# A change to a kernel

A Trainium2 kernel in raw Bass. Each change is traced through the code before it is run; then its result is given, and at the end why.

## The inputs

From the reference program:

~~~python
kernel_name = 'mk_dlrm_tower_d1_rec_r8_2b36f3'
~~~

The reference program's inputs, by name, type and shape:

~~~text
dense_ctx: float32 [2048, 16]
ids: int32 [2048, 16]
tbl_0: float32 [1250, 256]
tbl_1: float32 [12500, 256]
tbl_2: float32 [1000, 256]
tbl_3: float32 [12500, 256]
tbl_4: float32 [1250, 256]
tbl_5: float32 [1250, 256]
tbl_6: float32 [12500, 256]
tbl_7: float32 [12500, 256]
tbl_8: float32 [1000, 256]
tbl_9: float32 [12500, 256]
tbl_10: float32 [1250, 256]
tbl_11: float32 [12500, 256]
tbl_12: float32 [1250, 256]
tbl_13: float32 [12500, 256]
tbl_14: float32 [1000, 256]
tbl_15: float32 [1000, 256]
W_top1: float32 [64, 512]
b_top1: float32 [512]
W_top2: float32 [512, 256]
b_top2: float32 [256]
W_top3: float32 [256, 1]
L0_rec_Ws: float32 [3, 16, 256]
L0_rec_bs: float32 [3, 16]
~~~

## The kernel

This version passes the check below.

~~~python
from contextlib import ExitStack
import numpy as np
import concourse.bass as bass
from concourse import mybir
FP32 = mybir.dt.float32
INT32 = mybir.dt.int32
UINT32 = mybir.dt.uint32
ALU = mybir.AluOpType
ACT = mybir.ActivationFunctionType
AX = mybir.AxisListType
VOCABS = [1250, 12500, 1000, 12500, 1250, 1250, 12500, 12500, 1000, 12500, 1250, 12500, 1250, 12500, 1000, 1000]
P = 128
BATCH = 2048
F = 16
E = 256
LAYERS = 3
EC = E // P
ROWS = P // F
TILES = BATCH // ROWS
QUAD = 4
QUADS = TILES // QUAD
GROUP = 16
SLOTS = GROUP // QUAD
GROUPS = TILES // GROUP
BLOCKS = QUAD * EC * ROWS
WRAP = F + F // 2
SHIFTS = F // 2
PAIRS = SHIFTS * F + F // 2
PAIR_TILES = 2
HALVES = QUAD // PAIR_TILES
LAG1 = SLOTS + 3
LAG2 = 3 * SLOTS + 2
DENSE = 16
HID1, HID2 = 512, 256
COLS = ROWS * GROUP
H1 = HID1 // P
H2 = HID2 // P
RELUS0 = QUAD + 1
POOL_BLOCKS = {q: 8 if q < LAG1 + 1 or q > QUADS - SLOTS else 4 for q in [*range(1, LAG2 + 1), *range(QUADS - SLOTS + 1, QUADS)]}
VECTOR_QUADS = ((58, 61), (51, 53, 55, 57, 59, 62))
def others(k, q):
    return q - len([v for v in VECTOR_QUADS[k] if v < q]) if isinstance(q, int) else q
def pool_blocks(g, j):
    return POOL_BLOCKS.get(g * SLOTS + j, 0) if isinstance(g, int) else 0
def on_vector(k, q):
    return isinstance(q, int) and q in VECTOR_QUADS[k]
def at_least(eng, sem, value):
    if not isinstance(value, int) or value > 0:
        eng.wait_ge(sem, value)
def through(n):
    return min(n, GROUPS) if isinstance(n, int) else n
def exists(n, count):
    return not isinstance(n, int) or 0 <= n < count
def build(nc, tables, ids_t, id_top, id_base, w_cols, biases, ident, block_ones, own_field, ones,
          unpack_sel, dense_t, w_top1, b_top1, w_top2, b_top2, w_top3, y_out):
    ctx = ExitStack()
    with ctx:
        def sb(name, shape, dt=FP32):
            return ctx.enter_context(nc.sbuf_tensor(name, shape, dt))
        def ps(name, shape):
            return ctx.enter_context(nc.psum_tensor(name, shape, FP32))
        def sem(name):
            return ctx.enter_context(nc.semaphore(name))
        emb = sb("emb", [P, SLOTS, QUAD * E])
        emb_t = sb("emb_t", [P, SLOTS, BLOCKS * WRAP])
        prods = sb("prods", [P, 2, QUAD, EC * ROWS * PAIRS])
        relu0 = sb("relu0", [P, QUAD, PAIRS - F])
        own0 = sb("own0", [P, GROUP, F])
        own_sum0 = sb("own_sum0", [P, GROUP])
        proj = sb("proj", [P, TILES, 2, F])
        outer = sb("outer", [P, 2, 2, QUAD, F * F])
        z_all = sb("z_all", [P, LAYERS, TILES])
        z_diag = sb("z_diag", [P, 2, GROUP * F])
        z_rep = sb("z_rep", [P, 2, GROUP * F])
        ids_sb = sb("ids_sb", [P, TILES], INT32)
        rows_sb = sb("rows_sb", [P, TILES], INT32)
        rows_now = sb("rows_now", [P, GROUP], UINT32)
        id_lim = sb("id_lim", [P, 2], INT32)
        id_lim_f = sb("id_lim_f", [P, 2])
        w_sb = sb("w_sb", [P, LAYERS, EC, 2, 2 * F])
        bias_sb = sb("bias_sb", [P, LAYERS])
        ident_sb = sb("ident_sb", [P, P])
        ones_sb = sb("ones_sb", [P, P])
        own_sb = sb("own_sb", [P, F])
        unpack_sb = sb("unpack_sb", [P, LAYERS, ROWS, LAYERS * F])
        h0 = sb("h0", [LAYERS * F + DENSE, BATCH])
        w1_sb = sb("w1_sb", [LAYERS * F + DENSE, HID1])
        w2_sb = sb("w2_sb", [P, H1, HID2])
        w3_sb = sb("w3_sb", [P, H2])
        b_rows = sb("b_rows", [1, HID1 + HID2])
        one_row = sb("one_row", [1, 2 * COLS])
        h1 = sb("h1", [P, HID1 // P * COLS])
        h2 = sb("h2", [P, HID2 // P * COLS])
        y_sb = sb("y_sb", [1, BATCH])
        turn_ps = ps("turn_ps", [P, 2, QUAD * E])
        sum_ps = ps("sum_ps", [P, HALVES, 512])
        proj_ps = ps("proj_ps", [P, 512])
        rep_ps = ps("rep_ps", [P, 512])
        ids_in = sem("ids_in")
        consts_in = sem("consts_in")
        top_in = sem("top_in")
        dve_setup = sem("dve_setup")
        rows_ready = sem("rows_ready")
        rows_copied = sem("rows_copied")
        gathered = [sem(f"gathered{j}") for j in range(SLOTS)]
        turned = sem("turned")
        emb_t_ready = sem("emb_t_ready")
        prods_dve = sem("prods_dve")
        squares_ready = sem("squares_ready")
        prods_pool = sem("prods_pool")
        sums_done = sem("sums_done")
        relu0_ready = sem("relu0_ready")
        own_sum_ready = sem("own_sum_ready")
        proj_done = sem("proj_done")
        proj_ready = sem("proj_ready")
        z0_ready = sem("z0_ready")
        z_ready = [None, sem("z_ready1"), sem("z_ready2")]
        diag_ready = [sem(f"diag_ready{k}") for k in range(2)]
        rep_done = [sem(f"rep_done{k}") for k in range(2)]
        rep_ready = [sem(f"rep_ready{k}") for k in range(2)]
        outer_ready = [sem(f"outer_ready{k}") for k in range(2)]
        outer_vector = [sem(f"outer_vector{k}") for k in range(2)]
        relu_vector = [sem(f"relu_vector{k}") for k in range(2)]
        z_vector = [sem(f"z_vector{k}") for k in range(2)]
        unpacked = sem("unpacked")
        h0_ready = sem("h0_ready")
        h1_done = sem("h1_done")
        h1_ready = sem("h1_ready")
        h2_done = sem("h2_done")
        h2_ready = sem("h2_ready")
        y_done = sem("y_done")
        y_ready = sem("y_ready")
        y_stored = sem("y_stored")
        N_CONSTS = 6
        N_TOP = 7
        LAST = GROUPS - 1
        TOP_GROUPS = GROUPS - 4
        LOOP_FROM = 6
        def made(g, j):
            return 2 * (g * SLOTS + j + 1)
        def made_pool(g, j):
            return 2 * len([q for q in POOL_BLOCKS if q <= g * SLOTS + j])
        def before(g, j, by):
            return g + (j - by) // SLOTS, (j - by) % SLOTS
        def multiply(eng, j, b0, b1, own, done):
            x = emb_t[:, j, :].rearrange("p (n w) -> p n w", w=WRAP)[:, b0:b1, :]
            out = prods[:, j % 2, :, :].rearrange("p t (n k) -> p (t n) k", k=PAIRS)[:, b0:b1, :]
            step = [list(d) for d in x.ap]
            shifted = bass.AP(x.tensor, x.offset + 1, [step[0], step[1], [1, SHIFTS - 1], [1, F]])
            same = own[:, b0:b1, :]
            every = same[:, :, 0:F].rearrange("p n (u f) -> p n u f", u=1).broadcast_to([P, b1 - b0, SHIFTS - 1, F])
            eng.tensor_tensor(out[:, :, F:SHIFTS * F].rearrange("p n (s f) -> p n s f", f=F), every, shifted,
                              ALU.mult).then_inc(done, 1)
            eng.tensor_tensor(out[:, :, SHIFTS * F:], same[:, :, 0:F // 2], x[:, :, F // 2:F], ALU.mult).then_inc(done, 1)
        def quad_waits(eng, g, j):
            eng.wait_ge(emb_t_ready, 2 * (g * SLOTS + j + 1))
            at_least(eng, sums_done, HALVES * (g * SLOTS + j - 1))
        def outer_product(eng, k, g, j, out, done):
            q = g * SLOTS + j
            y = proj[:, bass.ds(q * QUAD, QUAD), k, :]
            y = y.rearrange("p t (f u) -> p t f u", u=1).broadcast_to([P, QUAD, F, F])
            z = z_rep[:, k, j * QUAD * F:(j + 1) * QUAD * F].rearrange("p (t u f) -> p t u f", u=1, f=F)
            z = z.broadcast_to([P, QUAD, F, F])
            eng.tensor_tensor(out.rearrange("p t (f g) -> p t f g", g=F), y, z, ALU.mult).then_inc(done, 1)
        def spread(eng, k, g):
            if exists(g, GROUPS):
                if k == 0:
                    eng.wait_ge(z0_ready, g + 1)
                else:
                    eng.wait_ge(z_ready[1], others(0, (g + 1) * SLOTS) * QUAD)
                    if isinstance(g, int):
                        at_least(eng, z_vector[0], (g + 1) * SLOTS - others(0, (g + 1) * SLOTS))
                at_least(eng, rep_ready[k], g)
                z = z_all[:, k, bass.ds(g * GROUP, GROUP)].rearrange("p (t u) -> p t u", u=1).broadcast_to([P, GROUP, F])
                m = own_sb[:].rearrange("p (u f) -> p u f", u=1).broadcast_to([P, GROUP, F])
                eng.tensor_tensor(z_diag[:, k, :].rearrange("p (t f) -> p t f", f=F), z, m, ALU.mult).then_inc(diag_ready[k], 1)
        def by_row(x, g, groups=1):
            return x.rearrange("p (r t) -> p r t", r=ROWS)[:, :, bass.ds(g * GROUP, groups * GROUP)]
        PAIR_COLS = 2 * COLS
        pair_h1 = prods[:, 1, 0, 0:H1 * PAIR_COLS]
        pair_h2 = prods[:, 1, 1, 0:H2 * PAIR_COLS]
        pair_features_ps = turn_ps[0:LAYERS * F, 1, 0:PAIR_COLS]
        pair_h1_ps = turn_ps[:, 0, :]
        pair_h2_ps = sum_ps[:, 0, :]
        pair_y_ps = sum_ps[0:1, 1, 0:PAIR_COLS]
        block = ctx.enter_context(nc.Block())
        @block.sync
        def _(sp):
            sp.dma_start(ids_sb[:], ids_t).then_inc(ids_in, 16)
            sp.dma_start(id_lim[:, 0:1], id_top).then_inc(ids_in, 16)
            sp.dma_start(id_lim[:, 1:2], id_base).then_inc(ids_in, 16)
            sp.dma_start(ident_sb[:], ident).then_inc(consts_in, 16)
            sp.dma_start(w_sb[:], w_cols).then_inc(consts_in, 16)
            sp.dma_start(bias_sb[:], biases).then_inc(consts_in, 16)
            sp.dma_start(ones_sb[:], block_ones).then_inc(consts_in, 16)
            sp.dma_start(own_sb[:], own_field).then_inc(consts_in, 16)
            sp.dma_start(unpack_sb[:], unpack_sel).then_inc(consts_in, 16)
            sp.dma_start(h0[LAYERS * F:, :], dense_t).then_inc(top_in, 16)
            sp.dma_start(w1_sb[:], w_top1).then_inc(top_in, 16)
            sp.dma_start(b_rows[:, 0:HID1], b_top1).then_inc(top_in, 16)
            sp.dma_start(w2_sb[:], w_top2).then_inc(top_in, 16)
            sp.dma_start(b_rows[:, HID1:], b_top2).then_inc(top_in, 16)
            sp.dma_start(w3_sb[:], w_top3).then_inc(top_in, 16)
            sp.dma_start(one_row[:], ones).then_inc(top_in, 16)
            sp.wait_ge(y_ready, TOP_GROUPS + 2)
            sp.dma_start(y_out, y_sb[:]).then_inc(y_stored, 16)
            sp.wait_ge(y_stored, 16)
        @block.gpsimd
        def _(pool):
            pool.wait_ge(rows_ready, 1)
            def take_rows(g, j):
                if exists(g, GROUPS):
                    q = g * SLOTS + j
                    at_least(pool, turned, q - SLOTS + 1)
                    at_least(pool, gathered[j], g * QUAD * 16)
                    nc.gpsimd.tensor_copy(rows_now[:, j * QUAD:(j + 1) * QUAD],
                                          rows_sb[:, bass.ds(q * QUAD, QUAD)].bitcast(UINT32)).then_inc(rows_copied, 1)
            def rows_taken(g, j):
                if exists(g, GROUPS):
                    pool.wait_ge(rows_copied, g * SLOTS + j + 1)
            def gather(g, j):
                if exists(g, GROUPS):
                    for i in range(QUAD):
                        nc.gpsimd.indirect_dma_start(
                            out=emb[:, j, i * E:(i + 1) * E], out_offset=None, in_=tables,
                            in_offset=bass.IndirectOffsetOnAxis(ap=rows_now[:, j * QUAD + i:j * QUAD + i + 1], axis=0),
                        ).then_inc(gathered[j], 16)
            def products(g, j):
                if exists(g, GROUPS) and pool_blocks(g, j):
                    quad_waits(pool, g, j)
                    multiply(nc.gpsimd, j, BLOCKS - pool_blocks(g, j), BLOCKS, emb_t[:, j, :].rearrange("p (n w) -> p n w", w=WRAP), prods_pool)
            def outer_products(k, g, j):
                if exists(g, GROUPS) and not on_vector(k, g * SLOTS + j):
                    n = others(k, g * SLOTS + j)
                    pool.wait_ge(rep_ready[k], g + 1)
                    at_least(pool, z_ready[k + 1], QUAD * (n - 1))
                    outer_product(nc.gpsimd, k, g, j, outer[:, k, (n if isinstance(n, int) else j) % 2, :, :], outer_ready[k])
            def step(g):
                for j in range(SLOTS):
                    take_rows(g + 1, j)
                    rows_taken(g + 1, j)
                    g1, j1 = before(g, j, -1)
                    products(g1, j1)
                    outer_products(1, *before(g, j, LAG2))
                    gather(g + 1, j)
                    outer_products(0, *before(g, j, LAG1))
            for j in range(SLOTS):
                take_rows(0, j)
            rows_taken(0, SLOTS - 1)
            for j in range(SLOTS):
                gather(0, j)
            pool.wait_ge(consts_in, N_CONSTS * 16)
            products(0, 0)
            for g in range(LOOP_FROM):
                step(g)
            with pool.Fori(LOOP_FROM, GROUPS - 1) as g:
                step(g)
            step(LAST)
            for k, q in ((0, 57), (1, 50), (0, 59), (1, 52), (0, 60), (1, 54), (0, 62), (0, 63),
                         (1, 56), (1, 58), (1, 60), (1, 61), (1, 63)):
                outer_products(k, *divmod(q, SLOTS))
        @block.vector
        def _(dve):
            dve.wait_ge(ids_in, 3 * 16)
            nc.vector.tensor_copy(id_lim_f[:], id_lim[:]).then_inc(dve_setup, 1)
            dve.wait_ge(dve_setup, 1)
            nc.vector.tensor_scalar(rows_sb[:], ids_sb[:], 0.0, id_lim_f[:, 0:1], ALU.max, ALU.min).then_inc(dve_setup, 1)
            dve.wait_ge(dve_setup, 2)
            nc.vector.tensor_scalar(rows_sb[:], rows_sb[:], id_lim_f[:, 1:2], None, ALU.add).then_inc(rows_ready, 1)
            dve.wait_ge(consts_in, N_CONSTS * 16)
            def finish0(g):
                if exists(g, GROUPS):
                    dve.wait_ge(relu0_ready, RELUS0 * SLOTS * (g + 1))
                    nc.vector.tensor_reduce(own_sum0[:], own0[:], AX.X, ALU.add).then_inc(own_sum_ready, 1)
                    dve.wait_ge(own_sum_ready, g + 1)
                    z = z_all[:, 0, bass.ds(g * GROUP, GROUP)]
                    nc.vector.scalar_tensor_tensor(out=z, in0=z, scalar=2.0, in1=own_sum0[:],
                                                   op0=ALU.mult, op1=ALU.add).then_inc(z0_ready, 1)
            def products(g, j):
                if exists(g, GROUPS):
                    quad_waits(dve, g, j)
                    multiply(nc.vector, j, 0, BLOCKS - pool_blocks(g, j), turn_ps[:, j % 2, :].rearrange("p (n f) -> p n f", f=F), prods_dve)
            def whole_quad(k, q):
                g, j = divmod(q, SLOTS)
                n = VECTOR_QUADS[k].index(q) + 1
                x = prods[:, 0, 2 * k + n % 2, 0:QUAD * F * F].rearrange("p (t n) -> p t n", t=QUAD)
                dve.wait_ge(sums_done, HALVES * QUADS)
                dve.wait_ge(rep_ready[k], g + 1)
                outer_product(nc.vector, k, g, j, x, outer_vector[k])
                dve.wait_ge(outer_vector[k], n)
                nc.vector.tensor_scalar(x, x, bias_sb[:, k + 1:k + 2], 0.0, ALU.add, ALU.max).then_inc(relu_vector[k], 1)
                dve.wait_ge(relu_vector[k], n)
                nc.vector.tensor_reduce(z_all[:, k + 1, q * QUAD:(q + 1) * QUAD], x, AX.X, ALU.add).then_inc(z_vector[k], 1)
            def step(g):
                for j in range(SLOTS):
                    products(*before(g, j, -1))
                    if j == 0:
                        spread(nc.vector, 1, g - 3)
                        finish0(g - 1)
                    if j == 1:
                        spread(nc.vector, 0, g - 1)
            products(0, 0)
            for g in range(LOOP_FROM):
                step(g)
            with dve.Fori(LOOP_FROM, GROUPS - 1) as g:
                step(g)
            step(LAST)
            spread(nc.vector, 1, LAST - 2)
            finish0(LAST)
            spread(nc.vector, 0, LAST)
            whole_quad(0, 58)
            whole_quad(1, 51)
            whole_quad(1, 53)
            spread(nc.vector, 1, LAST - 1)
            whole_quad(1, 55)
            whole_quad(0, 61)
            whole_quad(1, 57)
            spread(nc.vector, 1, LAST)
            whole_quad(1, 59)
            whole_quad(1, 62)
        @block.scalar
        def _(act):
            act.wait_ge(consts_in, N_CONSTS * 16)
            def take_turned(g, j):
                if exists(g, GROUPS):
                    q = g * SLOTS + j
                    act.wait_ge(turned, q + 1)
                    at_least(act, prods_dve, made(g - 1, j))
                    if pool_blocks(g - 1, j):
                        at_least(act, prods_pool, made_pool(g - 1, j))
                    at_least(act, proj_done, 2 * g - 1 + j // 2)
                    src = turn_ps[:, j % 2, :].rearrange("p (n f) -> p n f", f=F)
                    out = emb_t[:, j, :].rearrange("p (n w) -> p n w", w=WRAP)
                    nc.scalar.copy(out[:, :, 0:F], src).then_inc(emb_t_ready, 1)
                    nc.scalar.copy(out[:, :, F:WRAP], src[:, :, 0:F // 2]).then_inc(emb_t_ready, 1)
            def squares(g, j):
                if exists(g, GROUPS):
                    q = g * SLOTS + j
                    act.wait_ge(emb_t_ready, 2 * (q + 1))
                    at_least(act, sums_done, HALVES * (q - 1))
                    out = prods[:, j % 2, :, :].rearrange("p t (n k) -> p (t n) k", k=PAIRS)[:, :, 0:F]
                    nc.scalar.square(out, emb_t[:, j, :].rearrange("p (n w) -> p n w", w=WRAP)[:, :, 0:F]).then_inc(squares_ready, 1)
            def take_proj(g):
                if exists(g, GROUPS):
                    act.wait_ge(proj_done, 2 * g + 2)
                    nc.scalar.copy(proj[:, bass.ds(g * GROUP, GROUP), :, :],
                                   proj_ps[:].rearrange("p (k t f) -> p t k f", k=2, f=F)).then_inc(proj_ready, 1)
            def relu_pairs(g, j):
                if exists(g, GROUPS):
                    q = g * SLOTS + j
                    for i in range(QUAD):
                        h, t = i // PAIR_TILES, i % PAIR_TILES
                        act.wait_ge(sums_done, HALVES * q + h + 1)
                        nc.scalar.activation(relu0[:, i, :], sum_ps[:, h, t * PAIRS + F:(t + 1) * PAIRS], ACT.Relu,
                                             bias=bias_sb[:, 0:1], accum_out=z_all[:, 0, bass.ds(q * QUAD + i, 1)]).then_inc(relu0_ready, 1)
                    at_least(act, own_sum_ready, g)
                    own = sum_ps[:, :, 0:PAIR_TILES * PAIRS].rearrange("p h (t k) -> p h t k", k=PAIRS)[:, :, :, 0:F]
                    nc.scalar.activation(own0[:, j * QUAD:(j + 1) * QUAD, :].rearrange("p (h t) f -> p h t f", h=HALVES), own,
                                         ACT.Relu, bias=bias_sb[:, 0:1]).then_inc(relu0_ready, 1)
            def relu_outer(k, g, j):
                if exists(g, GROUPS) and not on_vector(k, g * SLOTS + j):
                    q = g * SLOTS + j
                    n = others(k, q)
                    act.wait_ge(outer_ready[k], n + 1)
                    for i in range(QUAD):
                        x = outer[:, k, (n if isinstance(n, int) else j) % 2, i, :]
                        nc.scalar.activation(x, x, ACT.Relu, bias=bias_sb[:, k + 1:k + 2],
                                             accum_out=z_all[:, k + 1, bass.ds(q * QUAD + i, 1)]).then_inc(z_ready[k + 1], 1)
            def take_rep(k, g):
                if exists(g, GROUPS):
                    act.wait_ge(rep_done[k], g + 1)
                    at_least(act, outer_ready[k], others(k, g * SLOTS))
                    if isinstance(g, int):
                        at_least(act, outer_vector[k], g * SLOTS - others(k, g * SLOTS))
                    nc.scalar.copy(z_rep[:, k, :], rep_ps[:, 0:GROUP * F]).then_inc(rep_ready[k], 1)
            def step(g):
                for j in range(SLOTS):
                    relu_pairs(*before(g, j, 1))
                    if j == 2:
                        take_rep(1, g - 3)
                    relu_outer(0, *before(g, j, LAG1 + 1))
                    if j == 0:
                        take_unpacked(g - 5)
                        relu_hidden2(g - 6)
                    if j == 1:
                        take_output(g - 6)
                        relu_hidden1(g - 5)
                    if j == 3:
                        take_proj(g)
                        take_rep(0, g - 1)
                    take_turned(*before(g, j, -2))
                    squares(*before(g, j, -1))
                    relu_outer(1, *before(g, j, LAG2 + 1))
            def take_unpacked(g):
                if exists(g, GROUPS):
                    act.wait_ge(unpacked, g + 1)
                    nc.scalar.copy(by_row(h0[0:LAYERS * F, :], g),
                                   rep_ps[0:LAYERS * F, 0:COLS].rearrange("p (r t) -> p r t", r=ROWS)).then_inc(h0_ready, 1)
            def relu_hidden1(g):
                if exists(g, GROUPS):
                    act.wait_ge(h1_done, g + 1)
                    nc.scalar.activation(h1[:], proj_ps[:, 0:H1 * COLS], ACT.Relu).then_inc(h1_ready, 1)
            def relu_hidden2(g):
                if exists(g, GROUPS):
                    act.wait_ge(h2_done, g + 1)
                    nc.scalar.activation(h2[:], proj_ps[:, 0:H2 * COLS], ACT.Relu).then_inc(h2_ready, 1)
            def take_output(g):
                if exists(g, GROUPS):
                    act.wait_ge(y_done, g + 1)
                    nc.scalar.copy(by_row(y_sb[:], g), rep_ps[0:1, 0:COLS].rearrange("p (r t) -> p r t", r=ROWS)).then_inc(y_ready, 1)
            take_turned(0, 0)
            take_turned(0, 1)
            squares(0, 0)
            step(0)
            act.wait_ge(top_in, N_TOP * 16)
            for g in range(1, LOOP_FROM):
                step(g)
            with act.Fori(LOOP_FROM, GROUPS - 1) as g:
                step(g)
            step(LAST)
            def top_pair(n, part):
                count = TOP_GROUPS + n + 1
                g = TOP_GROUPS + 2 * n
                if part == 0:
                    act.wait_ge(unpacked, count)
                    nc.scalar.copy(by_row(h0[0:LAYERS * F, :], g, 2),
                                   pair_features_ps.rearrange("p (r t) -> p r t", r=ROWS)).then_inc(h0_ready, 1)
                if part == 1:
                    act.wait_ge(h1_done, count)
                    nc.scalar.activation(pair_h1, pair_h1_ps, ACT.Relu).then_inc(h1_ready, 1)
                if part == 2:
                    act.wait_ge(h2_done, count)
                    nc.scalar.activation(pair_h2, pair_h2_ps, ACT.Relu).then_inc(h2_ready, 1)
                if part == 3:
                    act.wait_ge(y_done, count)
                    nc.scalar.copy(by_row(y_sb[:], g, 2), pair_y_ps.rearrange("p (r t) -> p r t", r=ROWS)).then_inc(y_ready, 1)
            def layer(k, q):
                relu_outer(k, *divmod(q, SLOTS))
            relu_pairs(LAST, SLOTS - 1)
            layer(0, 56)
            take_unpacked(LAST - 4)
            relu_hidden2(LAST - 5)
            layer(0, 57)
            take_output(LAST - 5)
            layer(1, 49)
            take_rep(1, LAST - 2)
            layer(0, 59)
            take_rep(0, LAST)
            relu_hidden1(LAST - 4)
            layer(1, 50)
            relu_hidden2(LAST - 4)
            layer(0, 60)
            take_output(LAST - 4)
            layer(0, 62)
            layer(1, 52)
            layer(0, 63)
            take_rep(1, LAST - 1)
            layer(1, 54)
            layer(1, 56)
            top_pair(0, 0)
            layer(1, 58)
            take_rep(1, LAST)
            top_pair(0, 1)
            layer(1, 60)
            top_pair(0, 2)
            layer(1, 61)
            top_pair(0, 3)
            layer(1, 63)
            for part in range(4):
                top_pair(1, part)
        @block.tensor
        def _(pe):
            pe.wait_ge(consts_in, N_CONSTS * 16)
            def turn(g, j):
                if exists(g, GROUPS):
                    q = g * SLOTS + j
                    pe.wait_ge(gathered[j], (g + 1) * QUAD * 16)
                    at_least(pe, emb_t_ready, 2 * (q - 1))
                    at_least(pe, prods_dve, made(*before(g, j, 2)))
                    for i in range(QUAD * EC):
                        last = nc.tensor.transpose(turn_ps[:, j % 2, i * P:(i + 1) * P], emb[:, j, i * P:(i + 1) * P], ident_sb[:])
                    last.then_inc(turned, 1)
            def sum_pairs(g, j):
                if exists(g, GROUPS):
                    q = g * SLOTS + j
                    pe.wait_ge(squares_ready, q + 1)
                    pe.wait_ge(prods_dve, made(g, j))
                    if pool_blocks(g, j):
                        pe.wait_ge(prods_pool, made_pool(g, j))
                    for h in range(HALVES):
                        at_least(pe, relu0_ready, RELUS0 * q)
                        x = prods[:, j % 2, h * PAIR_TILES:(h + 1) * PAIR_TILES, :]
                        x = x.rearrange("p t (c r k) -> p c r t k", c=EC, r=ROWS)
                        for c in range(EC):
                            for odd in range(2):
                                for s in range(ROWS // 2):
                                    last = nc.tensor.matmul(
                                        sum_ps[s * 2 * F:(s + 1) * 2 * F, h, 0:PAIR_TILES * PAIRS], w_sb[:, 0, c, odd, :],
                                        x[:, c, 2 * s + odd, :, :], start=c == 0 and odd == 0, stop=c == EC - 1 and odd == 1)
                        last.then_inc(sums_done, 1)
            def project(g, half):
                if exists(g, GROUPS):
                    quads = SLOTS // 2
                    cols = quads * QUAD * F
                    pe.wait_ge(emb_t_ready, 2 * (g * SLOTS + (half + 1) * quads))
                    at_least(pe, proj_ready, g)
                    at_least(pe, h1_ready, g - 4)
                    x = emb_t[:, half * quads:(half + 1) * quads, :].rearrange("p q (t c r w) -> p c r (q t) w", t=QUAD, c=EC, r=ROWS)
                    for k in range(2):
                        out = proj_ps[:, (2 * k + half) * cols:(2 * k + half + 1) * cols]
                        for c in range(EC):
                            for odd in range(2):
                                for s in range(ROWS // 2):
                                    last = nc.tensor.matmul(out[s * 2 * F:(s + 1) * 2 * F, :], w_sb[:, k + 1, c, odd, :],
                                                            x[:, c, 2 * s + odd, :, 0:F],
                                                            start=c == 0 and odd == 0, stop=c == EC - 1 and odd == 1)
                    last.then_inc(proj_done, 1)
            def repeat_z(k, g):
                if exists(g, GROUPS):
                    pe.wait_ge(diag_ready[k], g + 1)
                    if k == 0:
                        at_least(pe, rep_ready[1], g - 1)
                    else:
                        pe.wait_ge(rep_ready[0], through(g + 2))
                        at_least(pe, y_ready, min(g - 2, TOP_GROUPS) if isinstance(g, int) else g - 2)
                    nc.tensor.matmul(rep_ps[:, 0:GROUP * F], ones_sb[:], z_diag[:, k, :], start=True, stop=True).then_inc(rep_done[k], 1)
            def step(g):
                for j in range(SLOTS):
                    turn(*before(g, j, -2))
                    sum_pairs(g, j)
                    if j == 1:
                        repeat_z(1, g - 3)
                        project(g, 0)
                    if j == 2:
                        repeat_z(0, g - 1)
                        project(g, 1)
                    if j == 3:
                        unpack(g - 4)
                        hidden2(g - 5)
                    if j == 0:
                        output(g - 6)
                        hidden1(g - 5)
            def unpack(g):
                if exists(g, GROUPS):
                    for k in range(1, LAYERS):
                        quads = others(k - 1, (g + 1) * SLOTS)
                        pe.wait_ge(z_ready[k], quads * QUAD)
                        if isinstance(g, int):
                            at_least(pe, z_vector[k - 1], (g + 1) * SLOTS - quads)
                    pe.wait_ge(rep_ready[0], through(g + 4))
                    pe.wait_ge(rep_ready[1], through(g + 2))
                    for r in range(ROWS):
                        for k in range(LAYERS):
                            last = nc.tensor.matmul(rep_ps[0:LAYERS * F, r * GROUP:(r + 1) * GROUP], unpack_sb[:, k, r, :],
                                                    z_all[:, k, bass.ds(g * GROUP, GROUP)], start=k == 0, stop=k == LAYERS - 1)
                    last.then_inc(unpacked, 1)
            def hidden1(g):
                if exists(g, GROUPS):
                    pe.wait_ge(h0_ready, g + 1)
                    at_least(pe, h2_ready, g)
                    for i in range(H1):
                        out = proj_ps[:, i * COLS:(i + 1) * COLS]
                        nc.tensor.matmul(out, w1_sb[:, i * P:(i + 1) * P], by_row(h0[:], g), start=True, stop=False)
                        last = nc.tensor.matmul(out, b_rows[:, i * P:(i + 1) * P], one_row[:, 0:COLS], start=False, stop=True)
                    last.then_inc(h1_done, 1)
            def hidden2(g):
                if exists(g, GROUPS):
                    pe.wait_ge(h1_ready, g + 1)
                    pe.wait_ge(proj_ready, through(g + 6))
                    for i in range(H2):
                        out = proj_ps[:, i * COLS:(i + 1) * COLS]
                        for a in range(H1):
                            nc.tensor.matmul(out, w2_sb[:, a, i * P:(i + 1) * P], h1[:, a * COLS:(a + 1) * COLS],
                                             start=a == 0, stop=False)
                        last = nc.tensor.matmul(out, b_rows[:, HID1 + i * P:HID1 + (i + 1) * P], one_row[:, 0:COLS], start=False, stop=True)
                    last.then_inc(h2_done, 1)
            def output(g, ahead=2):
                if exists(g, GROUPS):
                    pe.wait_ge(h2_ready, g + 1)
                    pe.wait_ge(h0_ready, through(g + ahead))
                    for i in range(H2):
                        last = nc.tensor.matmul(rep_ps[0:1, 0:COLS], w3_sb[:, i:i + 1], h2[:, i * COLS:(i + 1) * COLS],
                                                start=i == 0, stop=i == H2 - 1)
                    last.then_inc(y_done, 1)
            turn(0, 0)
            turn(0, 1)
            step(0)
            pe.wait_ge(top_in, N_TOP * 16)
            for g in range(1, LOOP_FROM):
                step(g)
            with pe.Fori(LOOP_FROM, GROUPS - 1) as g:
                step(g)
            step(LAST)
            def top_pair(n):
                count = TOP_GROUPS + n + 1
                g = TOP_GROUPS + 2 * n
                pe.wait_ge(relu0_ready, RELUS0 * QUADS)
                pe.wait_ge(emb_t_ready, 2 * QUADS)
                pe.wait_ge(y_ready, count - 1)
                for k in range(1, LAYERS):
                    quads = others(k - 1, (g + 2) * SLOTS)
                    pe.wait_ge(z_ready[k], quads * QUAD)
                    at_least(pe, z_vector[k - 1], (g + 2) * SLOTS - quads)
                for r in range(ROWS):
                    for k in range(LAYERS):
                        last = nc.tensor.matmul(pair_features_ps[:, r * 2 * GROUP:(r + 1) * 2 * GROUP], unpack_sb[:, k, r, :],
                                                z_all[:, k, g * GROUP:(g + 2) * GROUP], start=k == 0, stop=k == LAYERS - 1)
                last.then_inc(unpacked, 1)
                pe.wait_ge(h0_ready, count)
                for i in range(H1):
                    out = pair_h1_ps[:, i * PAIR_COLS:(i + 1) * PAIR_COLS]
                    nc.tensor.matmul(out, w1_sb[:, i * P:(i + 1) * P], by_row(h0[:], g, 2), start=True, stop=False)
                    last = nc.tensor.matmul(out, b_rows[:, i * P:(i + 1) * P], one_row[:], start=False, stop=True)
                last.then_inc(h1_done, 1)
                pe.wait_ge(h1_ready, count)
                for i in range(H2):
                    out = pair_h2_ps[:, i * PAIR_COLS:(i + 1) * PAIR_COLS]
                    for a in range(H1):
                        nc.tensor.matmul(out, w2_sb[:, a, i * P:(i + 1) * P], pair_h1[:, a * PAIR_COLS:(a + 1) * PAIR_COLS],
                                         start=a == 0, stop=False)
                    last = nc.tensor.matmul(out, b_rows[:, HID1 + i * P:HID1 + (i + 1) * P], one_row[:], start=False, stop=True)
                last.then_inc(h2_done, 1)
                pe.wait_ge(h2_ready, count)
                for i in range(H2):
                    last = nc.tensor.matmul(pair_y_ps, w3_sb[:, i:i + 1], pair_h2[:, i * PAIR_COLS:(i + 1) * PAIR_COLS],
                                            start=i == 0, stop=i == H2 - 1)
                last.then_inc(y_done, 1)
            output(LAST - 5)
            repeat_z(1, LAST - 2)
            repeat_z(0, LAST)
            hidden1(LAST - 4)
            hidden2(LAST - 4)
            output(LAST - 4, 1)
            repeat_z(1, LAST - 1)
            pe.wait_ge(rep_ready[1], LAST)
            repeat_z(1, LAST)
            top_pair(0)
            top_pair(1)
def shape_constants():
    row_of = np.arange(P) // F
    unpack = np.zeros((ROWS, F, LAYERS, ROWS, LAYERS, F), np.float32)
    for r in range(ROWS):
        for k in range(LAYERS):
            unpack[r, range(F), k, r, k, range(F)] = 1.0
    return dict(
        id_top=np.tile(np.array(VOCABS, np.int32) - 1, ROWS).reshape(P, 1),
        id_base=np.tile(np.cumsum([0] + VOCABS[:-1]).astype(np.int32), ROWS).reshape(P, 1),
        ident=np.eye(P, dtype=np.float32), block_ones=(row_of[:, None] == row_of[None, :]).astype(np.float32),
        ones=np.ones((1, 2 * COLS), np.float32), own_field=np.tile(np.eye(F, dtype=np.float32), (ROWS, 1)),
        unpack_sel=unpack.reshape(P, LAYERS, ROWS, LAYERS * F))
def kernel(**inputs):
    import concourse.bacc as bacc
    from concourse.bass_utils import run_bass_kernel_spmd
    x = {name: np.asarray(a) for name, a in inputs.items()}
    ids = x["ids"].reshape(ROWS, TILES, F).transpose(0, 2, 1).reshape(P, TILES)
    w = x["L0_rec_Ws"].reshape(LAYERS, F, EC, P).transpose(3, 0, 2, 1)
    w_cols = np.zeros((P, LAYERS, EC, 2, 2 * F), w.dtype)
    w_cols[:, :, :, 0, :F] = w
    w_cols[:, :, :, 1, F:] = w
    const = shape_constants()
    arrays = {
        "tables": np.concatenate([x[f"tbl_{i}"] for i in range(F)], axis=0),
        "ids_t": ids, "id_top": const["id_top"], "id_base": const["id_base"],
        "w_cols": w_cols, "biases": np.tile(x["L0_rec_bs"].T, (ROWS, 1)),
        "ident": const["ident"], "block_ones": const["block_ones"], "own_field": const["own_field"],
        "ones": const["ones"], "unpack_sel": const["unpack_sel"], "dense_t": x["dense_ctx"].T,
        "w_top1": x["W_top1"], "b_top1": x["b_top1"].reshape(1, HID1),
        "w_top2": x["W_top2"].reshape(H1, P, HID2).transpose(1, 0, 2), "b_top2": x["b_top2"].reshape(1, HID2),
        "w_top3": x["W_top3"].reshape(H2, P).T,
    }
    arrays = {name: np.ascontiguousarray(a) for name, a in arrays.items()}
    nc = bacc.Bacc("TRN2", target_bir_lowering=False, num_devices=1)
    args = [nc.dram_tensor(name, a.shape, mybir.dt.from_np(a.dtype), kind="ExternalInput").ap() for name, a in arrays.items()]
    y = nc.dram_tensor("y", (1, BATCH), FP32, kind="ExternalOutput").ap()
    build(nc, *args, y)
    r = run_bass_kernel_spmd(nc, [arrays], core_ids=[0])
    return r.results[0]["y"].reshape(BATCH, 1)
~~~

## The check

Each version is built for the chip and then run in the instruction-level simulator with its race detector on. The run must end, and the outputs must be finite and agree with the reference within bounds. A version can fail by a data race, a semaphore race, a deadlock, NaN or inf, wrong values, a read of memory that it has not written, or a refusal by the build. The simulator fills memory that was never written with NaN and refuses most reads of bytes that still belong to an earlier tile.

## Change 1, to the kernel above

~~~diff
--- before.py
+++ after.py
@@ -52,7 +52,7 @@
 def exists(n, count):
     return not isinstance(n, int) or 0 <= n < count
 def build(nc, tables, ids_t, id_top, id_base, w_cols, biases, ident, block_ones, own_field, ones,
-          unpack_sel, dense_t, w_top1, b_top1, w_top2, b_top2, w_top3, y_out):
+          unpack_sel, dense_t, w_top1, b_top1, b_cols1, w_top2, b_top2, b_cols2, w_top3, y_out):
     ctx = ExitStack()
     with ctx:
         def sb(name, shape, dt=FP32):
@@ -87,8 +87,9 @@
         w1_sb = sb("w1_sb", [LAYERS * F + DENSE, HID1])
         w2_sb = sb("w2_sb", [P, H1, HID2])
         w3_sb = sb("w3_sb", [P, H2])
+        b_cols = sb("b_cols", [P, H1 + H2])
         b_rows = sb("b_rows", [1, HID1 + HID2])
-        one_row = sb("one_row", [1, 2 * COLS])
+        one_row = sb("one_row", [1, COLS])
         h1 = sb("h1", [P, HID1 // P * COLS])
         h2 = sb("h2", [P, HID2 // P * COLS])
         y_sb = sb("y_sb", [1, BATCH])
@@ -132,7 +133,7 @@
         y_ready = sem("y_ready")
         y_stored = sem("y_stored")
         N_CONSTS = 6
-        N_TOP = 7
+        N_TOP = 9
         LAST = GROUPS - 1
         TOP_GROUPS = GROUPS - 4
         LOOP_FROM = 6
@@ -179,10 +180,12 @@
         PAIR_COLS = 2 * COLS
         pair_h1 = prods[:, 1, 0, 0:H1 * PAIR_COLS]
         pair_h2 = prods[:, 1, 1, 0:H2 * PAIR_COLS]
-        pair_features_ps = turn_ps[0:LAYERS * F, 1, 0:PAIR_COLS]
-        pair_h1_ps = turn_ps[:, 0, :]
-        pair_h2_ps = sum_ps[:, 0, :]
-        pair_y_ps = sum_ps[0:1, 1, 0:PAIR_COLS]
+        pair_first_ps = turn_ps[0:2 * F, 1, 0:PAIR_COLS]
+        pair_last_ps = turn_ps[2 * F:LAYERS * F, 1, 512:512 + PAIR_COLS]
+        pair_h1_ps = [turn_ps[:, 0, 0:PAIR_COLS], turn_ps[:, 0, 512:512 + PAIR_COLS],
+                      sum_ps[:, 0, 0:PAIR_COLS], sum_ps[:, 1, 0:PAIR_COLS]]
+        pair_h2_ps = pair_h1_ps[0:H2]
+        pair_y_ps = proj_ps[0:1, 0:PAIR_COLS]
         block = ctx.enter_context(nc.Block())
         @block.sync
         def _(sp):
@@ -201,6 +204,8 @@
             sp.dma_start(w2_sb[:], w_top2).then_inc(top_in, 16)
             sp.dma_start(b_rows[:, HID1:], b_top2).then_inc(top_in, 16)
             sp.dma_start(w3_sb[:], w_top3).then_inc(top_in, 16)
+            sp.dma_start(b_cols[:, 0:H1], b_cols1).then_inc(top_in, 16)
+            sp.dma_start(b_cols[:, H1:], b_cols2).then_inc(top_in, 16)
             sp.dma_start(one_row[:], ones).then_inc(top_in, 16)
             sp.wait_ge(y_ready, TOP_GROUPS + 2)
             sp.dma_start(y_out, y_sb[:]).then_inc(y_stored, 16)
@@ -418,22 +423,26 @@
             with act.Fori(LOOP_FROM, GROUPS - 1) as g:
                 step(g)
             step(LAST)
-            def top_pair(n, part):
-                count = TOP_GROUPS + n + 1
-                g = TOP_GROUPS + 2 * n
-                if part == 0:
-                    act.wait_ge(unpacked, count)
-                    nc.scalar.copy(by_row(h0[0:LAYERS * F, :], g, 2),
-                                   pair_features_ps.rearrange("p (r t) -> p r t", r=ROWS)).then_inc(h0_ready, 1)
-                if part == 1:
-                    act.wait_ge(h1_done, count)
-                    nc.scalar.activation(pair_h1, pair_h1_ps, ACT.Relu).then_inc(h1_ready, 1)
-                if part == 2:
-                    act.wait_ge(h2_done, count)
-                    nc.scalar.activation(pair_h2, pair_h2_ps, ACT.Relu).then_inc(h2_ready, 1)
-                if part == 3:
-                    act.wait_ge(y_done, count)
-                    nc.scalar.copy(by_row(y_sb[:], g, 2), pair_y_ps.rearrange("p (r t) -> p r t", r=ROWS)).then_inc(y_ready, 1)
+            def pair_features(n, first):
+                act.wait_ge(unpacked, TOP_GROUPS + 2 * n + (1 if first else 2))
+                rows, src = (slice(0, 2 * F), pair_first_ps) if first else (slice(2 * F, LAYERS * F), pair_last_ps)
+                nc.scalar.copy(by_row(h0[rows, :], TOP_GROUPS + 2 * n, 2),
+                               src.rearrange("p (r t) -> p r t", r=ROWS)).then_inc(h0_ready, 1)
+            def pair_hidden1(n):
+                for i in range(H1):
+                    act.wait_ge(h1_done, TOP_GROUPS + H1 * n + i + 1)
+                    cols = slice(i * PAIR_COLS, (i + 1) * PAIR_COLS)
+                    nc.scalar.activation(pair_h1[:, cols], pair_h1_ps[i], ACT.Relu,
+                                         bias=b_cols[:, i:i + 1]).then_inc(h1_ready, 1)
+            def pair_hidden2(n):
+                for i in range(H2):
+                    act.wait_ge(h2_done, TOP_GROUPS + H2 * n + i + 1)
+                    nc.scalar.activation(pair_h2[:, i * PAIR_COLS:(i + 1) * PAIR_COLS], pair_h2_ps[i], ACT.Relu,
+                                         bias=b_cols[:, H1 + i:H1 + i + 1]).then_inc(h2_ready, 1)
+            def pair_output(n):
+                act.wait_ge(y_done, TOP_GROUPS + n + 1)
+                nc.scalar.copy(by_row(y_sb[:], TOP_GROUPS + 2 * n, 2),
+                               pair_y_ps.rearrange("p (r t) -> p r t", r=ROWS)).then_inc(y_ready, 1)
             def layer(k, q):
                 relu_outer(k, *divmod(q, SLOTS))
             relu_pairs(LAST, SLOTS - 1)
@@ -446,28 +455,32 @@
             take_rep(1, LAST - 2)
             layer(0, 59)
             take_rep(0, LAST)
+            layer(1, 50)
             relu_hidden1(LAST - 4)
-            layer(1, 50)
+            layer(0, 60)
+            layer(1, 52)
             relu_hidden2(LAST - 4)
-            layer(0, 60)
+            layer(0, 62)
             take_output(LAST - 4)
-            layer(0, 62)
-            layer(1, 52)
             layer(0, 63)
             take_rep(1, LAST - 1)
             layer(1, 54)
             layer(1, 56)
-            top_pair(0, 0)
+            pair_features(0, True)
+            pair_features(0, False)
             layer(1, 58)
             take_rep(1, LAST)
-            top_pair(0, 1)
+            pair_hidden1(0)
             layer(1, 60)
-            top_pair(0, 2)
+            pair_hidden2(0)
             layer(1, 61)
-            top_pair(0, 3)
+            pair_output(0)
+            pair_features(1, True)
             layer(1, 63)
-            for part in range(4):
-                top_pair(1, part)
+            pair_features(1, False)
+            pair_hidden1(1)
+            pair_hidden2(1)
+            pair_output(1)
         @block.tensor
         def _(pe):
             pe.wait_ge(consts_in, N_CONSTS * 16)
@@ -561,7 +574,7 @@
                     for i in range(H1):
                         out = proj_ps[:, i * COLS:(i + 1) * COLS]
                         nc.tensor.matmul(out, w1_sb[:, i * P:(i + 1) * P], by_row(h0[:], g), start=True, stop=False)
-                        last = nc.tensor.matmul(out, b_rows[:, i * P:(i + 1) * P], one_row[:, 0:COLS], start=False, stop=True)
+                        last = nc.tensor.matmul(out, b_rows[:, i * P:(i + 1) * P], one_row[:], start=False, stop=True)
                     last.then_inc(h1_done, 1)
             def hidden2(g):
                 if exists(g, GROUPS):
@@ -572,7 +585,7 @@
                         for a in range(H1):
                             nc.tensor.matmul(out, w2_sb[:, a, i * P:(i + 1) * P], h1[:, a * COLS:(a + 1) * COLS],
                                              start=a == 0, stop=False)
-                        last = nc.tensor.matmul(out, b_rows[:, HID1 + i * P:HID1 + (i + 1) * P], one_row[:, 0:COLS], start=False, stop=True)
+                        last = nc.tensor.matmul(out, b_rows[:, HID1 + i * P:HID1 + (i + 1) * P], one_row[:], start=False, stop=True)
                     last.then_inc(h2_done, 1)
             def output(g, ahead=2):
                 if exists(g, GROUPS):
@@ -591,37 +604,36 @@
             with pe.Fori(LOOP_FROM, GROUPS - 1) as g:
                 step(g)
             step(LAST)
-            def top_pair(n):
-                count = TOP_GROUPS + n + 1
+            def pair_features(n, first):
+                pe.wait_ge(emb_t_ready, 2 * QUADS)
+                pe.wait_ge(h0_ready, TOP_GROUPS + 2 * n)
                 g = TOP_GROUPS + 2 * n
+                layers = (0, 1) if first else (2,)
+                out, cols = (pair_first_ps, slice(0, 2 * F)) if first else (pair_last_ps, slice(2 * F, LAYERS * F))
+                quads = others(layers[-1] - 1, (g + 2) * SLOTS)
+                pe.wait_ge(z_ready[layers[-1]], quads * QUAD)
+                at_least(pe, z_vector[layers[-1] - 1], (g + 2) * SLOTS - quads)
+                for r in range(ROWS):
+                    for k in layers:
+                        last = nc.tensor.matmul(out[:, r * 2 * GROUP:(r + 1) * 2 * GROUP], unpack_sb[:, k, r, cols],
+                                                z_all[:, k, g * GROUP:(g + 2) * GROUP], start=k == layers[0], stop=k == layers[-1])
+                last.then_inc(unpacked, 1)
+            def pair_top(n):
                 pe.wait_ge(relu0_ready, RELUS0 * QUADS)
-                pe.wait_ge(emb_t_ready, 2 * QUADS)
-                pe.wait_ge(y_ready, count - 1)
-                for k in range(1, LAYERS):
-                    quads = others(k - 1, (g + 2) * SLOTS)
-                    pe.wait_ge(z_ready[k], quads * QUAD)
-                    at_least(pe, z_vector[k - 1], (g + 2) * SLOTS - quads)
-                for r in range(ROWS):
-                    for k in range(LAYERS):
-                        last = nc.tensor.matmul(pair_features_ps[:, r * 2 * GROUP:(r + 1) * 2 * GROUP], unpack_sb[:, k, r, :],
-                                                z_all[:, k, g * GROUP:(g + 2) * GROUP], start=k == 0, stop=k == LAYERS - 1)
-                last.then_inc(unpacked, 1)
-                pe.wait_ge(h0_ready, count)
+                pe.wait_ge(proj_ready, GROUPS)
+                pe.wait_ge(y_ready, TOP_GROUPS + n)
+                pe.wait_ge(h0_ready, TOP_GROUPS + 2 * n + 2)
                 for i in range(H1):
-                    out = pair_h1_ps[:, i * PAIR_COLS:(i + 1) * PAIR_COLS]
-                    nc.tensor.matmul(out, w1_sb[:, i * P:(i + 1) * P], by_row(h0[:], g, 2), start=True, stop=False)
-                    last = nc.tensor.matmul(out, b_rows[:, i * P:(i + 1) * P], one_row[:], start=False, stop=True)
-                last.then_inc(h1_done, 1)
-                pe.wait_ge(h1_ready, count)
+                    nc.tensor.matmul(pair_h1_ps[i], w1_sb[:, i * P:(i + 1) * P],
+                                     by_row(h0[:], TOP_GROUPS + 2 * n, 2), start=True, stop=True).then_inc(h1_done, 1)
                 for i in range(H2):
-                    out = pair_h2_ps[:, i * PAIR_COLS:(i + 1) * PAIR_COLS]
                     for a in range(H1):
-                        nc.tensor.matmul(out, w2_sb[:, a, i * P:(i + 1) * P], pair_h1[:, a * PAIR_COLS:(a + 1) * PAIR_COLS],
-                                         start=a == 0, stop=False)
-                    last = nc.tensor.matmul(out, b_rows[:, HID1 + i * P:HID1 + (i + 1) * P], one_row[:], start=False, stop=True)
-                last.then_inc(h2_done, 1)
-                pe.wait_ge(h2_ready, count)
+                        pe.wait_ge(h1_ready, TOP_GROUPS + H1 * n + a + 1)
+                        last = nc.tensor.matmul(pair_h2_ps[i], w2_sb[:, a, i * P:(i + 1) * P],
+                                                pair_h1[:, a * PAIR_COLS:(a + 1) * PAIR_COLS], start=a == 0, stop=a == H1 - 1)
+                    last.then_inc(h2_done, 1)
                 for i in range(H2):
+                    pe.wait_ge(h2_ready, TOP_GROUPS + H2 * n + i + 1)
                     last = nc.tensor.matmul(pair_y_ps, w3_sb[:, i:i + 1], pair_h2[:, i * PAIR_COLS:(i + 1) * PAIR_COLS],
                                             start=i == 0, stop=i == H2 - 1)
                 last.then_inc(y_done, 1)
@@ -632,10 +644,14 @@
             hidden2(LAST - 4)
             output(LAST - 4, 1)
             repeat_z(1, LAST - 1)
+            pair_features(0, True)
+            pair_features(0, False)
             pe.wait_ge(rep_ready[1], LAST)
             repeat_z(1, LAST)
-            top_pair(0)
-            top_pair(1)
+            pair_top(0)
+            pair_features(1, True)
+            pair_features(1, False)
+            pair_top(1)
 def shape_constants():
     row_of = np.arange(P) // F
     unpack = np.zeros((ROWS, F, LAYERS, ROWS, LAYERS, F), np.float32)
@@ -646,7 +662,7 @@
         id_top=np.tile(np.array(VOCABS, np.int32) - 1, ROWS).reshape(P, 1),
         id_base=np.tile(np.cumsum([0] + VOCABS[:-1]).astype(np.int32), ROWS).reshape(P, 1),
         ident=np.eye(P, dtype=np.float32), block_ones=(row_of[:, None] == row_of[None, :]).astype(np.float32),
-        ones=np.ones((1, 2 * COLS), np.float32), own_field=np.tile(np.eye(F, dtype=np.float32), (ROWS, 1)),
+        ones=np.ones((1, COLS), np.float32), own_field=np.tile(np.eye(F, dtype=np.float32), (ROWS, 1)),
         unpack_sel=unpack.reshape(P, LAYERS, ROWS, LAYERS * F))
 def kernel(**inputs):
     import concourse.bacc as bacc
@@ -664,8 +680,8 @@
         "w_cols": w_cols, "biases": np.tile(x["L0_rec_bs"].T, (ROWS, 1)),
         "ident": const["ident"], "block_ones": const["block_ones"], "own_field": const["own_field"],
         "ones": const["ones"], "unpack_sel": const["unpack_sel"], "dense_t": x["dense_ctx"].T,
-        "w_top1": x["W_top1"], "b_top1": x["b_top1"].reshape(1, HID1),
-        "w_top2": x["W_top2"].reshape(H1, P, HID2).transpose(1, 0, 2), "b_top2": x["b_top2"].reshape(1, HID2),
+        "w_top1": x["W_top1"], "b_top1": x["b_top1"].reshape(1, HID1), "b_cols1": x["b_top1"].reshape(H1, P).T,
+        "w_top2": x["W_top2"].reshape(H1, P, HID2).transpose(1, 0, 2), "b_top2": x["b_top2"].reshape(1, HID2), "b_cols2": x["b_top2"].reshape(H2, P).T,
         "w_top3": x["W_top3"].reshape(H2, P).T,
     }
     arrays = {name: np.ascontiguousarray(a) for name, a in arrays.items()}
~~~

### Trace

1. The hunks in order.
   - `build` gains `b_cols1` and `b_cols2`. SBUF gains `b_cols` [128, 6], and `one_row` shrinks to [1, 128]. `N_TOP` goes from 7 to 9, and two DMAs are added on `top_in`.
   - The pair PSUM views move. Features take `turn_ps` half 1 in two pieces, hidden 1 takes four banks, hidden 2 takes two of those, and the output takes `proj_ps`.
   - Scalar: `top_pair` becomes `pair_features`, `pair_hidden1`, `pair_hidden2` and `pair_output`. The tail is reordered, and bias moves into the activation.
   - Tensor: `top_pair` becomes `pair_features` and `pair_top`. Bias matmuls leave the pair path, and the first features run before `repeat_z(1, LAST)`.
   - `ones` becomes [1, 128], and the host arrays gain the two bias layouts.

2. Constants: TILES 256, QUADS 64, GROUPS 16, SLOTS 4, LAST 15, TOP_GROUPS 12, COLS 128, PAIR_COLS 256, H1 4, H2 2. SBUF adds 24 bytes and drops 512, so space does not grow.

3. Arguments and DMA counts. The dict order `w_top1, b_top1, b_cols1, w_top2, b_top2, b_cols2, w_top3` matches the signature. The DMAs on `top_in` now number 9, so 9 × 16 = 144 is the full total, and act and PE both wait for it before group 1. `reshape(H1, P).T` puts bias element i·128+p at [p, i], which `b_cols[:, i:i + 1]` reads. Hidden 2 is offset by H1 on both sides. `one_row[:]` has 128 columns, equal to COLS in `hidden1` and `hidden2`.

4. PSUM layout. `turn_ps` is 8 KiB per partition, banks 0-3. `sum_ps` is banks 4 and 5, `proj_ps` 6, `rep_ps` 7. `pair_first_ps` is bank 2, partitions 0-31; `pair_last_ps` is bank 3, partitions 32-47. Hidden 1 uses banks 0, 1, 4, 5. Hidden 2 uses 0 and 1. The output uses 6. Each output is 1 KiB within one bank. Output start partition 32 with 16 columns fits a column tile of 32; the Trainium skill requires starts of 0/32/64/96. The copy into `h0[32:48]` stays on partitions 32-47.

5. Is accumulation disturbed by `start` in bank 2? Each r runs layer 0 with start, then layer 1, before the next r opens. The start clears bits over the bank, not data, and no earlier group is still open. Bank 3 gets single matmuls with both start and stop.

6. `turn_ps` half 1 is also read by Vector products (`own` is `turn_ps[:, j % 2, :]`), and the features lost the `relu0_ready` wait. Can q = 63 still be reading? PE already executed `pe.wait_ge(prods_dve, made(g, j))` in `sum_pairs(15, 3)`, value 128, which covers every Vector product. The act copies are covered by `emb_t_ready` ≥ 128. Both readers have finished.

7. Does `pair_features(0, True)` see layer 0 of `z_all`? `repeat_z(0, LAST)` earlier on PE waits `diag_ready[0]` ≥ 16, and Vector's `spread(0, 15)` follows `z0_ready` ≥ 16. All of layer 0 is written.
   Layer 1: others(0, 56) = 56, so `z_ready[1]` ≥ 224. Act takes that layer in ascending order, the loop ending at quad 55, so 224 means quads 0-55.
   Layer 2: others(1, 56) = 53, so `z_ready[2]` ≥ 212, with `z_vector[1]` ≥ 3. Act's sequence 0..50, 52, 54 makes exactly 53; Vector's 51, 53, 55 makes three.

8. Pair 1: `z_ready[1]` ≥ 248 with `z_vector[0]` ≥ 2, then `z_ready[2]` ≥ 232 with `z_vector[1]` ≥ 6. The second is met by act's `layer(1, 63)` and Vector's `whole_quad(1, 62)`. Act waits for `unpacked` 15 before `layer(1, 63)`; that is the True half, which needs only layers 0 and 1. Splitting the features is what avoids a cycle here, and `layer(1, 63)` comes before act's wait for 16.

9. Counters. `unpacked`: 12 singles, then 13, 14, 15, 16; act waits 12 + 2n + 1 or 2. `h0_ready`: PE requires 12, then 14 before features and 14, 16 in `pair_top`. `h1_done`/`h1_ready`: 12 + 4n + i + 1, ending at 20. `h2_done`/`h2_ready`: 12 + 2n + i + 1, ending at 16. `y_done`/`y_ready` end at 14, and sync waits 14. Single-group waits such as `h0_ready` 12 in `output(11, 1)` stay at or below 12. Each counter is incremented by one engine.

10. Reordered act tail, tested for a cycle.
   - `layer(1, 52)` needs Pool's (1, 52): `rep_ready[1]` ≥ 14 and `z_ready[2]` ≥ 200. `take_rep(1, 13)` and quads through 49 precede it.
   - Pool's (0, 60) needs `z_ready[1]` ≥ 232, quads 0-57. Pool's (1, 54) needs 204, met by `layer(1, 50)`. Pool's (0, 63) needs 240, met by `layer(0, 60)`.
   - `relu_hidden2(11)` needs PE `hidden2(11)`, which needs `h1_ready` 12, earlier on act.
   - `take_output(11)` then lets `repeat_z(1, 14)` through. Its diagonal needs `z_ready[1]` ≥ 236, quads 0-57 and 59, already taken.
   - `take_rep(1, 14)` needs Pool's (1, 54) and three Vector outer products; the third, in `whole_quad(1, 55)`, needs only `rep_ready[1]` ≥ 14.

11. PE now performs features 0 before `repeat_z(1, 15)`. Its False half needs act's `layer(1, 54)`, after `take_rep(1, 14)`, whose matmul PE issued earlier. Act then waits for 13 and 14, both already issued on PE. `take_rep(1, 15)` follows `layer(1, 58)` and does not depend on `pair_top(0)`. Its fifth Vector outer product, quad 59, needs only `rep_ready[1]` ≥ 15. No cycle forms.

12. Bank reuse in `pair_top`. Banks 4 and 5 are free by `relu0_ready` ≥ 320. Banks 0 and 1 are free by step 6. Bank 6 is free because `output(11, 1)` waited `h2_ready` 12, after act read the last single hidden layer.
   Hidden 2 block 0 overwrites bank 0 only after `h1_ready` 13, when act has read it; act may then be reading bank 1, a different RAM. Block 1 starts after a = 3 required `h1_ready` 16, so bank 1 is free.
   For pair 1, banks 0 and 1 were released by the `h2_ready` 14 wait, and bank 6 by `y_ready` 13. Banks 2 and 3 were released by `h0_ready` 14.

13. SBUF reuse. `pair_h1` and `pair_h2` lie in `prods[:, 1]`; Vector's whole quads use `prods[:, 0]`. Act waited `sums_done` for quad 63, so the pair sums no longer read them. On pair 1, act has passed `h2_done` 14 and `y_done` 13, so the PE readers of pair 0 are finished. Feature copies for pair 1 touch different `h0` columns and follow `pair_top(0)`.

14. `rep_ps` with the later `take_output(11)`: `output(11, 1)` follows act's `relu_hidden2(11)`, itself after `take_rep(0, 15)`. `repeat_z(1, 14)` waits `y_ready` 12. Both neighbours stay ordered.

15. No fault survives. The riskiest new access is the early feature write into `turn_ps` half 1 without the `relu0_ready` wait; the `prods_dve` wait in `sum_pairs` closes it, together with `emb_t_ready` ≥ 128. The forecast is a pass.

Verdict before the run: it passes the check (chance of passing: 88 in 100).

### Result

The version passed the check.

## Why change 1 passed

A near version failed with a data race:

~~~text
PsumBankConflict: PSUM bank conflict (core 0): Activation READ(turn_ps) and the earlier PE WRITE(turn_ps) both use PSUM bank 0, partitions 0-31, and nothing orders them: the earlier instruction is PE instruction #4170 and engine Activation is only synchronized with PE instructions through #4169.
Prior Instruction I-5198 :  PE Matmult out=[dt.float32@turn_ps_set+256:[[2048, 128], [1, 256]]] in=[dt.float32@h0_set+192:[[2048, 64], [256, 8], [1, 32]], dt.float32@w1_sb_set+128:[[512, 64], [1, 128]]] start_tensor_calc=True stop_tensor_calc=True tile_size=(64, 128) tile_position=(0, 0)  update:S[h1_done]++1
[cut]
~~~

From that version to this one:

~~~diff
--- before.py
+++ after.py
@@ -183,6 +183,7 @@
         pair_first_ps = turn_ps[0:2 * F, 1, 0:PAIR_COLS]
         pair_last_ps = turn_ps[2 * F:LAYERS * F, 1, 512:512 + PAIR_COLS]
-        pair_h1_ps = [turn_ps[:, 0, 0:512], turn_ps[:, 0, 512:1024]]
-        pair_h2_ps = [sum_ps[:, 0, 0:PAIR_COLS], sum_ps[:, 1, 0:PAIR_COLS]]
+        pair_h1_ps = [turn_ps[:, 0, 0:PAIR_COLS], turn_ps[:, 0, 512:512 + PAIR_COLS],
+                      sum_ps[:, 0, 0:PAIR_COLS], sum_ps[:, 1, 0:PAIR_COLS]]
+        pair_h2_ps = pair_h1_ps[0:H2]
         pair_y_ps = proj_ps[0:1, 0:PAIR_COLS]
         block = ctx.enter_context(nc.Block())
@@ -432,5 +433,5 @@
                     act.wait_ge(h1_done, TOP_GROUPS + H1 * n + i + 1)
                     cols = slice(i * PAIR_COLS, (i + 1) * PAIR_COLS)
-                    nc.scalar.activation(pair_h1[:, cols], pair_h1_ps[i // 2][:, i % 2 * PAIR_COLS:(i % 2 + 1) * PAIR_COLS], ACT.Relu,
+                    nc.scalar.activation(pair_h1[:, cols], pair_h1_ps[i], ACT.Relu,
                                          bias=b_cols[:, i:i + 1]).then_inc(h1_ready, 1)
             def pair_hidden2(n):
@@ -624,5 +625,5 @@
                 pe.wait_ge(h0_ready, TOP_GROUPS + 2 * n + 2)
                 for i in range(H1):
-                    nc.tensor.matmul(pair_h1_ps[i // 2][:, i % 2 * PAIR_COLS:(i % 2 + 1) * PAIR_COLS], w1_sb[:, i * P:(i + 1) * P],
+                    nc.tensor.matmul(pair_h1_ps[i], w1_sb[:, i * P:(i + 1) * P],
                                      by_row(h0[:], TOP_GROUPS + 2 * n, 2), start=True, stop=True).then_inc(h1_done, 1)
                 for i in range(H2):
~~~

The easiest place to break is hidden layer 1 of a pair. PE issues four matmuls with no wait between them, each ending in `.then_inc(h1_done, 1)`. Act starts reading block i once `h1_done` reaches `TOP_GROUPS + H1 * n + i + 1`, so it reads block 0 while PE may be writing block 1.

The list `pair_h1_ps` keeps this right. It gives the four blocks banks 0, 1, 4 and 5, with one 1 KiB block in each. In the near version, `turn_ps[:, 0, 0:512]` held blocks 0 and 1 in bank 0. Its message names the PE write at `turn_ps_set+256` with weights at `w1_sb_set+128`, which is block 1. The operand `h0_set+192` is column 12 × 16, so this is pair 0. Act is synchronized only through #4169, and the conflicting write is #4170. The Activation instruction is not printed; it is likely the block 0 read.

Hidden 2 reuses banks 0 and 1 safely. Its block 0 follows `h1_ready` 13. Its block 1 follows the a = 3 wait for `h1_ready` 16.

The deciding rule is in both the message and the Trainium skill's PSUM page: two engines need ordering per bank and 32-partition quadrant, even on disjoint columns.

On a chip. No chip run of this version is shown, and a pass in the simulator leaves that open.

The trace in hindsight. The forecast was right. Step 4's bank list and step 12's reuse order decide it. Neither step states that act reads hidden 1 block 0 while PE writes block 1, and step 15 ranks another access as the riskiest.

Two claims are false. Step 10: quad 55 "needs only `rep_ready[1]` ≥ 14". `whole_quad` also waits `sums_done` ≥ 128, and it queues behind `spread(nc.vector, 1, LAST - 1)`, which needs `z_ready[1]` ≥ 236. Step 11: quad 59 "needs only `rep_ready[1]` ≥ 15". It too waits `sums_done` ≥ 128, and it queues behind the spread needing `z_ready[1]` ≥ 248. Act's earlier layer 0 calls meet both. The pass settles the cycle doubts of steps 8, 10 and 11 in the simulator.

To carry over. When one completion count per matmul group is split into a count per block so that a reader can start early, check that the block being read and the block being written lie in different PSUM banks (or quadrants), not merely in different columns.
